# A change to a kernel

A Trainium2 kernel in Tile. Each change is traced through the code before it is run; then its result is given, and at the end why.

## The inputs

From the reference program:

~~~python
kernel_name = 'mk_decoder_postln_d2_seqx_r8_086ed8'
~~~

The reference program's inputs, by name, type and shape:

~~~text
x: float32 [32, 56, 128]
ctx_1024: float32 [32, 1500, 128]
L0_attn_wq: float32 [128, 128]
L0_attn_bq: float32 [128]
L0_attn_wk: float32 [128, 128]
L0_attn_bk: float32 [128]
L0_attn_wv: float32 [128, 128]
L0_attn_bv: float32 [128]
L0_attn_wo: float32 [128, 128]
L0_attn_bo: float32 [128]
L0_xattn_Wk: float32 [128, 128]
L0_xattn_Wv: float32 [128, 128]
L0_xattn_bv: float32 [128]
L0_xattn_Wq: float32 [128, 128]
L0_xattn_bq: float32 [128]
L0_xattn_Wo: float32 [128, 128]
L0_xattn_bo: float32 [128]
L0_ffn_w_up: float32 [8, 512, 128]
L0_ffn_w_down: float32 [8, 128, 512]
L0_ffn_b_up: float32 [8, 512]
L0_ffn_b_down: float32 [8, 128]
L0_ffn_w_router: float32 [8, 128]
L1_attn_ln_g: float32 [128]
L1_attn_ln_b: float32 [128]
L1_attn_mix_w: float32 [128, 1, 3]
L1_attn_mix_b: float32 [128]
L1_attn_Wi: float32 [128, 128]
L1_attn_bi: float32 [128]
L1_attn_Wsin: float32 [128, 32]
L1_attn_bsin: float32 [32]
L1_attn_Wd: float32 [128, 32]
L1_attn_bd: float32 [32]
L1_attn_Wsel: float32 [128, 32]
L1_attn_bsel: float32 [32]
L1_attn_Wso: float32 [32, 128]
L1_attn_bso: float32 [128]
L1_attn_Wg: float32 [128, 128]
L1_attn_bg: float32 [128]
L1_attn_Wout: float32 [128, 128]
L1_attn_bout: float32 [128]
L1_xattn_ln_gamma: float32 [128]
L1_xattn_ln_beta: float32 [128]
L1_xattn_w_q: float32 [128, 1024]
L1_xattn_w_kv: float32 [128, 2048]
L1_xattn_w_out: float32 [1024, 128]
L1_xattn_b_out: float32 [128]
L1_xattn_gate: float32 [1]
L1_ffn_shared_gate: float32 [256, 128]
L1_ffn_shared_up: float32 [256, 128]
L1_ffn_shared_down: float32 [128, 256]
L1_ffn_gate_w: float32 [8, 128, 256]
L1_ffn_up_w: float32 [8, 128, 256]
L1_ffn_down_w: float32 [8, 256, 128]
L1_ffn_router_w: float32 [8, 128]
L1_ffn_routing_bias: float32 [8]
~~~

## The kernel

This version passes the check below. Parts that the changes do not touch are left out, as marked.

~~~python
import math
from contextlib import ExitStack
import concourse.bass as bass
import concourse.tile as tile
from concourse import mybir
from concourse.masks import make_identity
from concourse._compat import with_exitstack
F32 = mybir.dt.float32
AF = mybir.ActivationFunctionType
ALU = mybir.AluOpType
AX = mybir.AxisListType
B, S, D, SK = 32, 56, 128, 1500
TP = 2 * S
NPAIR = B // 2
NJ = 2
G = 2 * NJ
T = NJ * TP
GROUPS = [[0], [1]] + [[p, p + 1] for p in range(2, NPAIR, 2)]
NG = len(GROUPS)
H0, DH0, WIN = 16, 8, 32
H1, DH1 = 16, 64
E = 8
U0, U1 = 512, 256
SD = 32
PK, CK = 125, 12
PSPLIT = 112
NS, CS = 3, 4
EPS = 1e-5
TAIL = 96
NEG = -1.0e30
SQ = [
    "wq0", "wk0", "wv0", "wo0", "xq0", "xk0", "xv0", "xo0", "wi1", "wg1", "wout1",
]
C_SIN = len(SQ) * D
C_DEC = C_SIN + SD
C_SEL = C_DEC + SD
C_R0 = C_SEL + SD
C_R1 = C_R0 + E
N_SQ = C_R1 + E
VEC = [
    "bq0", "bk0", "bv0", "xbq0", "xbv0", "lng1", "lnb1", "mixb1", "mw0", "mw1", "mw2",
    "bi1", "bg1", "bso1", "xg1", "xb1",
]
C_BUP = len(VEC)
N_VEC = C_BUP + E * U0 // D
SVEC = ["bsin1", "bdec1", "bsel1"]
ROW = ["bo0", "xbo0", "bout1", "xbo1"]
C_RB = len(ROW) * D
C_GATE = C_RB + E
N_ROW = C_GATE + 1
CYCLE = 1 / 2400
MATMUL_MIN, TRANSPOSE = 0.23, 0.145
PRE_US, POST_US, PAIR_US = 71.3, 31.0, 78.5
PROJECT_US = 3.6
BLOCKS = ((0, 512), (512, 384))
@with_exitstack
def decoder_kernel(
    ctx: ExitStack,
    tc: tile.TileContext,
    x: bass.AP,
    mem: bass.AP,
    sq_w: bass.AP,
    vecs: bass.AP,
    svecs: bass.AP,
    rows: bass.AP,
    wup0: bass.AP,
    wdn0: bass.AP,
    bdn0: bass.AP,
    wso1: bass.AP,
    heads1: bass.AP,
    shared1: bass.AP,
    gate1: bass.AP,
    up1: bass.AP,
    down1: bass.AP,
    out: bass.AP,
):
    nc = tc.nc
    PSUM = bass.MemoryType.PSUM
    P = 128
    NQ = H1 * S
    const = ctx.enter_context(tc.tile_pool(name="const", bufs=1))
    p_s = ctx.enter_context(tc.tile_pool(name="p_s", bufs=3, space=PSUM))
    p_v = ctx.enter_context(tc.tile_pool(name="p_v", bufs=2, space=PSUM))
    p_t = ctx.enter_context(tc.tile_pool(name="p_t", bufs=1, space=PSUM))
    p_f = ctx.enter_context(tc.tile_pool(name="p_f", bufs=2, space=PSUM))
    dram = ctx.enter_context(tc.tile_pool(name="dram", bufs=1, space=bass.MemoryType.DRAM))
    place = {"aside": None}
    def bank(pool, tag):
        if pool is p_f and place["aside"]:
            pool, tag = p_s, "s"
        return pool.tile([P, 512], F32, tag=tag, name=tag)
    class Aside:
        def __init__(self, parts):
            self.parts = [[t, 0] for t in parts]
            self.slots, self.turn = {}, {}
        def tile(self, shape, tag, bufs):
            n = math.prod(shape[1:])
            if tag not in self.slots:
                self.slots[tag], self.turn[tag] = [], 0
                for _ in range(bufs):
                    part = next(p for p in self.parts if p[1] + n <= p[0].shape[1])
                    self.slots[tag].append(part[0][:, part[1] : part[1] + n])
                    part[1] += n
            t = self.slots[tag][self.turn[tag]]
            self.turn[tag] = (self.turn[tag] + 1) % len(self.slots[tag])
            t = t[: shape[0]]
            if len(shape) == 3:
                t = t.rearrange("p (a b) -> p a b", a=shape[1])
            return t
    class Shelf:
        def __init__(self, name, bufs):
            self.pool, self.bufs = ctx.enter_context(tc.tile_pool(name=name, bufs=bufs)), bufs
        def tile(self, shape, dtype, tag, name, bufs=None):
            if place["aside"]:
                return place["aside"].tile(shape, tag, bufs or self.bufs)
            return self.pool.tile(shape, dtype, tag=tag, name=name, bufs=bufs or self.bufs)
    clock = {"pe": 0.0}
    def mm(ps, lhsT, rhs, start=True, stop=True):
        nc.tensor.matmul(ps, lhsT=lhsT, rhs=rhs, start=start, stop=stop)
        n = math.prod(rhs.shape[1:])
        k, m = lhsT.shape[0], math.prod(lhsT.shape[1:])
        part = 0.5 if k <= 32 else 0.25 if m <= 32 else 0.5 if m <= 64 else 1.0
        clock["pe"] += part * max(4 * n * CYCLE + 0.016, MATMUL_MIN)
    def tr(ps, in_):
        k = in_.shape[0]
        nc.tensor.transpose(ps, in_, ident[:k, :k])
        clock["pe"] += TRANSPOSE
    x_first = [const.tile([TP, D], F32, name=f"x_first{i}") for i in range(2)]
    for i, t in enumerate(x_first):
        nc.scalar.dma_start(t, x[i * TP : (i + 1) * TP, :])
    ident = const.tile([P, P], F32, name="ident")
    make_identity(nc, ident)
    sq = const.tile([P, N_SQ], F32, name="sq")
    vec = const.tile([P, N_VEC], F32, name="vec")
    nc.sync.dma_start(vec, vecs)
    nc.sync.dma_start(sq[:, : 4 * D], sq_w[:, : 4 * D])
    row = const.tile([P, N_ROW], F32, name="row")
    nc.sync.dma_start(row, rows.to_broadcast([P, N_ROW]))
    svec = const.tile([SD, len(SVEC)], F32, name="svec")
    nc.sync.dma_start(svec, svecs)
    wso = const.tile([SD, D], F32, name="wso")
    nc.sync.dma_start(wso, wso1)
    bdn = const.tile([E, D], F32, name="bdn")
    nc.sync.dma_start(bdn, bdn0)
    w_sh = const.tile([P, 3 * U1], F32, name="w_sh")
    m1 = const.tile([P, H1, D], F32, name="m1")
    n1 = const.tile([P, H1, D], F32, name="n1")
    cxN = [const.tile([PK, CK, D + 1], F32, name=f"cxN{i}") for i in range(2)]
    amN = [const.tile([PK, CK, D + 1], F32, name=f"amN{i}") for i in range(2)]
    amT = const.tile([P, CK * PK], F32, name="amT")
    memT = [dram.tile([P, CK * PK], F32, tag=f"memT{b}", name=f"memT{b}") for b in range(B)]
    qo = [const.tile([P, 2, NQ], F32, name=f"qo{i}") for i in range(3)]
    qpad0 = const.tile([P, G, 64], F32, name="qpad")
    nc.gpsimd.memset(qpad0, 0.0)
    hp0 = const.tile([P, G, S + 2], F32, name="hp")
    def load_context(t, b):
        rows_of = mem[b].rearrange("(p c) d -> p c d", p=PK)
        for lo, hi in ((0, PSPLIT), (PSPLIT, PK)):
            nc.sync.dma_start(t[lo:hi, :, :D], rows_of[lo:hi])
    def sqw(name):
        i = SQ.index(name)
        return sq[:, i * D : (i + 1) * D]
    def vcol(name):
        i = VEC.index(name)
        return vec[:, i : i + 1]
    def rowb(name):
        i = ROW.index(name)
        return row[:TP, i * D : (i + 1) * D]
    hmask = const.tile([P, H0], F32, name="hmask")
    nc.gpsimd.memset(hmask, 1.0)
    nc.gpsimd.affine_select(
        out=hmask, in_=hmask, compare_op=ALU.is_ge, fill=0.0, base=0,
        pattern=[[-DH0, H0]], channel_multiplier=1,
    )
    nc.gpsimd.affine_select(
        out=hmask, in_=hmask, compare_op=ALU.is_ge, fill=0.0, base=DH0 - 1,
        pattern=[[DH0, H0]], channel_multiplier=-1,
    )
    hmask4 = const.tile([P, 4], F32, name="hmask4")
    nc.vector.tensor_reduce(hmask4, hmask.rearrange("p (g r) -> p r g", g=4), AX.X, ALU.max)
    vmask = const.tile([TP, 2, 32], F32, name="vmask")
    nc.gpsimd.memset(vmask, 1.0)
    lower = const.tile([TP, 2, 32], F32, name="lower")
    nc.gpsimd.memset(lower, 1.0)
    for t, first in ((vmask, 0), (lower, 1)):
        for base, sign in ((-first * DH0, 1), ((first + 1) * DH0 - 1, -1)):
            nc.gpsimd.affine_select(
                out=t, in_=t, compare_op=ALU.is_ge, fill=0.0, base=base,
                pattern=[[-sign * 2 * DH0, 2], [sign, 32]], channel_multiplier=0,
            )
    for t, base, mult in ((vmask, S - 1, -1), (lower, -S, 1)):
        nc.gpsimd.affine_select(
            out=t, in_=t, compare_op=ALU.is_ge, fill=0.0, base=base,
            pattern=[[0, 2], [0, 32]], channel_multiplier=mult,
        )
    nc.gpsimd.tensor_tensor(vmask, vmask, lower, ALU.add)
    wmask = const.tile([P, S], F32, name="wmask")
    nc.gpsimd.memset(wmask, 0.0)
    for b in range(2):
        for base, step, mult in ((WIN, -1, 1), (WIN, 1, -1)):
            nc.gpsimd.affine_select(
                out=wmask[64 * b : 64 * b + 64], in_=wmask[64 * b : 64 * b + 64],
                compare_op=ALU.is_ge, fill=NEG, base=base,
                pattern=[[step, S]], channel_multiplier=mult,
            )
    eid = const.tile([TP, NJ, E], F32, name="eid")
    eid_far = const.tile([TP, NJ, E], F32, name="eid_far")
    mhalf = const.tile([P, 1], F32, name="mhalf")
    tgate = const.tile([P, 1], F32, name="tgate")
    gbias = const.tile([TP, D], F32, name="gbias")
    hbg = const.tile([P, 1], F32, name="hbg")
    hsv = const.tile([SD, len(SVEC)], F32, name="hsv")
    hwso = const.tile([SD, D], F32, name="hwso")
    def late_constants():
        for t in (*cxN, *amN):
            nc.gpsimd.memset(t[:, :, D : D + 1], 1.0)
        nc.gpsimd.iota(
            eid, pattern=[[0, NJ], [1, E]], base=0, channel_multiplier=0,
            allow_small_or_imprecise_dtypes=True,
        )
        nc.gpsimd.tensor_scalar(eid_far, eid, float(E), None, ALU.add)
        nc.gpsimd.memset(mhalf, -0.5)
        nc.scalar.activation(tgate, row[:, C_GATE : C_GATE + 1], AF.Tanh)
        nc.gpsimd.tensor_scalar(gbias, rowb("xbo1"), tgate[:TP], None, ALU.mult)
        nc.gpsimd.tensor_scalar(hbg, vcol("bg1"), 0.5, None, ALU.mult)
        nc.gpsimd.tensor_scalar(hsv, svec, 0.5, None, ALU.mult)
        nc.gpsimd.tensor_scalar(hwso, wso, 0.5, None, ALU.mult)
        nc.gpsimd.memset(hp0, 0.0)
    def fold_heads(hw):
        for dst, a, b, sc in ((m1, 0, 1, DH1**-0.5), (n1, 2, 3, 1.0)):
            for q in range(2):
                for par in range(2):
                    ps = bank(p_v, "v")
                    r0 = par * DH1
                    for i in range(4):
                        mm(
                            ps[:, i * D : (i + 1) * D],
                            hw[r0 : r0 + DH1, a, 4 * q + i, :],
                            hw[r0 : r0 + DH1, b, 4 * q + i, :],
                        )
                    nc.vector.tensor_scalar_mul(
                        dst[:, 8 * q + par : 8 * q + 8 : 2, :],
                        ps.rearrange("p (h d) -> p h d", h=4), sc,
                    )
                    yield
    sbig = ctx.enter_context(tc.tile_pool(name="sbig", bufs=1))
    mid = Shelf("mid", 1)
    work = Shelf("work", 2)
    tiny = Shelf("tiny", 4)
    wst = ctx.enter_context(tc.tile_pool(name="wst", bufs=2))
    def here(tile, tag):
        return place["aside"].tile(tile.shape, tag, 1) if place["aside"] else tile
    def contexts_0():
        return amN if place["aside"] else cxN
    def wide_tile(tag, n=T, bufs=1):
        return work.tile([P, T], F32, tag=tag, name=tag, bufs=bufs)[:, :n]
    def tok_tile(tag, bufs=2):
        return work.tile([TP, D], F32, tag=tag, name=tag, bufs=bufs)
    def big_tile(i):
        return mid.tile([P, H0 * TP], F32, tag=f"big{i}", name=f"big{i}")
    def hidden_tile():
        return mid.tile([P, U0 // D, T], F32, tag="hT", name="hT", bufs=2)
    def pair(t, j):
        return t[:, j * TP : (j + 1) * TP]
    def linear(lhsT, rhs, n, m=P):
        ps = bank(p_f, "f")
        mm(ps[:m, :n], lhsT, rhs)
        return ps[:m, :n]
    def affine(out, in_, bias, scale=1.0):
        nc.scalar.activation(out, in_, AF.Identity, bias=bias, scale=scale)
    def transposed(tiles):
        ps = bank(p_f, "f")
        for j, t in enumerate(tiles):
            tr(pair(ps, j), t)
        return ps[:, : len(tiles) * TP]
    def to_features(tiles, tag):
        t = wide_tile(tag)[:, : len(tiles) * TP]
        nc.vector.tensor_copy(t, transposed(tiles))
        return t
    def moments(r):
        st = tiny.tile([TP, 6], F32, tag="st", name="st")
        nc.vector.bn_stats(st, r)
        mv = tiny.tile([TP, 2], F32, tag="mv", name="mv", bufs=8)
        nc.vector.bn_aggr(mv, st)
        return mv
    def root(mv, mul, add):
        rs = tiny.tile([TP, 1], F32, tag="rs", name="rs", bufs=8)
        nc.vector.tensor_scalar(rs, mv[:, 1:2], mul, add, ALU.mult, ALU.add)
        nc.gpsimd.tensor_tensor(rs, rs, mhalf[:TP], ALU.pow)
        return rs
    def scaled(r, mv, rs, tag, bufs=2):
        y = tok_tile(tag, bufs)
        nc.vector.tensor_scalar(y, r, mv[:, 0:1], rs, ALU.subtract, ALU.mult)
        return y
    def measure(r):
        mv = moments(r)
        return r, mv, root(mv, 1.0, EPS)
    def normalize(r, tag, bufs=2):
        return scaled(*measure(r), tag, bufs)
    def measure_twice(r):
        mv = moments(r)
        return r, mv, root(mv, 1.0 + EPS, EPS * EPS), root(mv, 1.0, EPS)
    def normalized_twice(ms, tag, bufs=2):
        hs = [scaled(r, mv, rs, "h") for r, mv, rs, _ in ms]
        return [(scaled(r, mv, rs, tag, bufs), h) for (r, mv, _, rs), h in zip(ms, hs)]
    def plus(a, b, tag="r"):
        r = tok_tile(tag)
        nc.vector.tensor_tensor(r, a, b, ALU.add)
        return r
    def ahead(a, b, tag="res", bufs=2):
        r = tok_tile(tag, bufs)
        nc.gpsimd.tensor_tensor(r, a, b, ALU.add)
        return r
    obias = const.tile([TP, D], F32, name="obias")
    made, late = [], []
    def make_obias():
        nc.vector.tensor_tensor(
            obias, linear(vcol("bv0").to_broadcast([P, TP]), sqw("wo0"), D, TP), rowb("bo0"), ALU.add
        )
    HOP, NORM, LOAD = 2.5, 6.0, 14.0
    class Gelu(float):
        pass
    table = {"gelu": True}
    def self_attention(xs):
        nj, nt, nb = len(xs), len(xs) * TP, 2 * len(xs)
        n_s, n_t = H0 * S, H0 // 2 * P
        sa, sta = big_tile(0), big_tile(1)
        xd = sta[:, n_t : n_t + 2 * nt].rearrange("p (b r s) -> p b r s", b=nb, r=2)
        nc.vector.tensor_copy(
            xd,
            transposed(xs).rearrange("p (b s) -> p b s", b=nb)
            .unsqueeze(2).to_broadcast([P, nb, 2, S]),
        )
        xT = xd[:, :, 0, :]
# ... lines 335 to 338 left out
        yield HOP
        qpad = here(qpad0, "qpad")[:, :nb]
        kT, oT = wide_tile("kT0", nt), wide_tile("oT0", nt)
        affine(
            qpad[:, :, :S],
            linear(sqw("wq0"), xT, nt).rearrange("p (b s) -> p b s", b=nb), vcol("bq0"),
        )
        yield 0
# ... lines 347 to 349 left out
        for j in range(nj):
            v = hidden_tile().rearrange("p u t -> p (u t)")[:TP, : 2 * H0 // 2 * 32]
            v = v.rearrange("p (i r f) -> p i r f", i=8, r=2)
            ps = bank(p_f, "f")
            for b in range(2):
                xb = xd[:, 2 * j + b].rearrange("p r s -> p (r s)")
                mm(ps[:TP, b * D : (b + 1) * D], xb, sqw("wv0"))
            nc.vector.tensor_tensor(
                v,
                ps[:TP, : 2 * D].rearrange("p (i f) -> p i f", i=8)
                .unsqueeze(2).to_broadcast([TP, 8, 2, 32]),
                vmask.unsqueeze(1).to_broadcast([TP, 8, 2, 32]),
                ALU.mult,
            )
            kb = mid.tile([P, 4, TP], F32, tag="kb", name="kb", bufs=2)
            kb = kb.rearrange("p r t -> p (r t)").rearrange("p (b r k) -> p b r k", b=2, r=4)
            nc.gpsimd.tensor_tensor(
                kb,
                pair(kT, j).rearrange("p (b k) -> p b k", b=2)
                .unsqueeze(2).to_broadcast([P, 2, 4, S]),
                hmask4.unsqueeze(1).unsqueeze(3).to_broadcast([P, 2, 4, S]),
                ALU.mult,
            )
# ... lines 373 to 379 left out
        for j in range(nj):
            s = sa[:, j * n_s : (j + 1) * n_s]
            s3 = s.rearrange("p (h k) -> p h k", h=H0)
            mx = tiny.tile([P, H0], F32, tag="mx16", name="mx16")
            for q in range(2):
                pss = []
                for i in (2 * q, 2 * q + 1):
                    r = slice(32 * i, 32 * i + 32)
                    ps = bank(p_f, "f")
                    for b in range(2):
                        mm(
# ... lines 391 to 394 left out
                for i, ps in zip((2 * q, 2 * q + 1), pss):
                    nc.vector.scalar_tensor_tensor(
                        s3[:, 4 * i : 4 * i + 4, :],
                        ps[:, :w].rearrange("p (h k) -> p h k", h=4),
                        DH0**-0.5,
                        wmask.unsqueeze(1).to_broadcast([P, 4, S]),
                        ALU.mult, ALU.add,
                    )
                c = slice(8 * q, 8 * q + 8)
                nc.vector.tensor_reduce(mx[:, c], s3[:, c, :], AX.X, ALU.max)
                nc.vector.tensor_tensor(
                    s3[:, c, :], s3[:, c, :],
                    mx[:, c].unsqueeze(2).to_broadcast([P, 8, S]), ALU.subtract,
                )
                nc.scalar.activation(
# ... lines 410 to 413 left out
        for j in range(nj):
# ... lines 415 to 417 left out
            for i in range(2):
                ps = bank(p_f, "f")
                for h in range(4):
                    c = (4 * i + h) * 2 * S
                    tr(ps[:TP, h * P : (h + 1) * P], s[:, c : c + 2 * S])
                nc.scalar.copy(st[:, i * 512 : (i + 1) * 512], ps[:TP])
                yield 0
            yield HOP
            pz = bank(p_f, "f")
            for r in range(2):
                for i in range(4):
# ... lines 429 to 431 left out
                    )
            po = bank(p_f, "f")
            for b in range(2):
                for r in range(2):
# ... lines 436 to 442 left out
            rz = work.tile([P, TP], F32, tag="o0", name="o0", bufs=1)
# ... lines 444 to 457 left out
    def load_x0(pp):
        cxN = contexts_0()
        for i in range(2):
            b = 2 * pp + i
            load_context(cxN[i], b)
    def cross_attention_0(xs, g):
        nj, nt, nb = len(xs), len(xs) * TP, 2 * len(xs)
        cxN, qpad = contexts_0(), here(qpad0, "qpad")[:, :nb]
        xT = to_features(xs, "xT")
        res = [ahead(t, rowb("xbo0")) for t in xs]
# ... lines 468 to 471 left out
        nc.scalar.mul(
            qpad[:, :, :S],
            linear(sqw("xk0"), qp, nt).rearrange("p (b s) -> p b s", b=nb),
            1.0 / math.sqrt(D),
        )
        w = CS * PK
        for p in range(nj):
            cxT = [big_tile(i) for i in range(2)]
            for i in range(2):
                for k in range(NS):
                    ps = bank(p_f, "f")
                    for c in range(CS):
                        tr(ps[:, c * PK : (c + 1) * PK], cxN[i][:, k * CS + c, :D])
                    copy = nc.vector.tensor_copy if k == 1 else nc.scalar.copy
                    copy(cxT[i][:, k * w : (k + 1) * w], ps[:, :w])
                    yield 0
                nc.sync.dma_start(memT[2 * GROUPS[g][p] + i], cxT[i][:, : CK * PK])
            yield 0.4
            pr = cxT[0]
            mx = tiny.tile([P, NS], F32, tag="mx", name="mx")
            for k in range(NS):
                ps = bank(p_f, "f")
                for i in range(2):
                    mm(
                        ps[64 * i : 64 * i + 64, :w], qpad[:, 2 * p + i, :],
                        cxT[i][:, k * w : (k + 1) * w],
                    )
                nc.scalar.copy(pr[:, k * w : (k + 1) * w], ps[:, :w])
                nc.vector.tensor_reduce(
                    mx[:, k : k + 1], pr[:, k * w : (k + 1) * w], AX.X, ALU.max
                )
                yield 0
            nm = tiny.tile([P, 1], F32, tag="nm", name="nm")
            nc.vector.tensor_reduce(nm, mx, AX.X, ALU.max, negate=True)
            for k in range(NS):
                nc.scalar.activation(
                    pr[:, k * w : (k + 1) * w], pr[:, k * w : (k + 1) * w], AF.Exp, bias=nm
                )
            yield 5.0
            pt = cxT[1][:PK, : CK * P].rearrange("p (c q) -> p c q", c=CK)
            for k in range(NS):
                ps = bank(p_f, "f")
                for c in range(CS):
                    lo = (k * CS + c) * PK
                    tr(ps[:PK, c * P : (c + 1) * P], pr[:, lo : lo + PK])
                copy = nc.scalar.copy if k == 1 else nc.vector.tensor_copy
                copy(
                    pt[:, k * CS : (k + 1) * CS, :],
                    ps[:PK].rearrange("p (c q) -> p c q", c=CS),
                )
                yield 0
            yield 0.8
            po = bank(p_f, "f")
            for c in range(CK):
                for i in range(2):
# ... lines 527 to 530 left out
            rz = tiny.tile([P, 1], F32, tag="rz", name="rz")
            nc.vector.reciprocal(rz, po[:, D : D + 1])
            o = work.tile([P, D], F32, tag="ao0", name="ao0")
# ... lines 534 to 538 left out
            yield 2.5
            ps = bank(p_f, "f")
            tr(ps[:, :P], o)
            nc.vector.tensor_copy(
                pair(oT, p).rearrange("p (b s) -> p b s", b=2),
# ... lines 544 to 556 left out
    def top2(lg):
        nj = lg.shape[1]
        def col(tag):
            return tiny.tile([TP, nj], F32, tag=tag, name=tag, bufs=2)
        def all_(tag):
            return tiny.tile([TP, nj, E], F32, tag=tag, name=tag, bufs=2)
        def wide_of(c):
            return c.unsqueeze(2).to_broadcast([TP, nj, E])
        picks = []
        for n in range(2):
# ... lines 567 to 571 left out
            first = col("first")
            nc.vector.tensor_reduce(first, eq, AX.X, ALU.min)
            hot = all_(f"hot{n}")
            nc.vector.tensor_tensor(hot, eid[:, :nj], wide_of(first), ALU.is_equal)
# ... lines 576 to 581 left out
    def mix(picks, weights):
        nj = weights[0].shape[1]
        w = tiny.tile([TP, nj, E], F32, tag="wmix", name="wmix", bufs=2)
        t = tiny.tile([TP, nj, E], F32, tag="wtmp", name="wtmp", bufs=2)
        for dst, (_, hot), p in zip((w, t), picks, weights):
            nc.vector.tensor_tensor(dst, hot, p.unsqueeze(2).to_broadcast([TP, nj, E]), ALU.mult)
        nc.vector.tensor_tensor(w, w, t, ALU.add)
        return w
    def router(xT, c0, nj=NJ):
        ps = bank(p_f, "f")
        for j in range(nj):
            mm(ps[:TP, j * E : (j + 1) * E], pair(xT, j), sq[:, c0 : c0 + E])
        return ps[:TP, : nj * E].rearrange("p (j e) -> p j e", j=nj)
    def down(hT, w, nu, j):
        ps = bank(p_f, "f")
        for u in range(nu):
            mm(
                ps[:TP, :D], pair(hT[:, u, :], j), w[:, u * D : (u + 1) * D],
                start=(u == 0), stop=(u == nu - 1),
            )
        return ps[:TP, :D]
    def experts_0(xs, then=None):
        nj, nt = len(xs), len(xs) * TP
        nu = U0 // D
        def weights(e):
            wu = wst.tile([P, U0], F32, tag="w0", name="wu0", bufs=4)
            nc.sync.dma_start(wu, wup0[:, e * U0 : (e + 1) * U0])
            wd = wst.tile([P, U0], F32, tag="w0", name="wd0", bufs=4)
            nc.sync.dma_start(wd, wdn0[:, e * U0 : (e + 1) * U0])
            return wu, wd
# ... lines 612 to 614 left out
        lg = tiny.tile([TP, nj, E], F32, tag="lg", name="lg", bufs=2)
        nc.vector.tensor_copy(lg, router(xT, C_R0, nj))
        picks = top2(lg)
        p1 = tiny.tile([TP, nj], F32, tag="p1", name="p1", bufs=2)
        p2 = tiny.tile([TP, nj], F32, tag="p2", name="p2", bufs=2)
# ... lines 620 to 626 left out
        for e in range(E + 1):
            last = (ws, hT)
            if e < E:
                if e > 0:
                    ws = nxt
                if e + 1 < E:
                    nxt = weights(e + 1)
                if then and e == 5:
                    then()
                hT = hidden_tile()[:, :, :nt]
                for u0 in range(0, nu, 2):
                    yield Gelu(0)
                    ps = bank(p_f, "f")
                    for k in range(2):
                        u = u0 + k
# ... lines 642 to 648 left out
            if e == 1:
                yield 0
                wT = work.tile([E, T], F32, tag="wT", name="wT", bufs=1)[:, :nt]
                ps = bank(p_f, "f")
                for j in range(nj):
                    tr(pair(ps[:E], j), w[:, j, :])
                nc.vector.tensor_copy(wT, ps[:E, :nt])
                yield HOP
# ... lines 657 to 666 left out
    def recurrent_mixer(both):
        nj, nt, nb = len(both), len(both) * TP, 2 * len(both)
        hp = here(hp0, "hp")[:, :nb]
        res, hs = [], [h for _, h in both]
        for t, _ in both:
# ... lines 672 to 675 left out
        affine(
            hp[:, :, 1 : S + 1], transposed(hs).rearrange("p (b s) -> p b s", b=nb),
            vcol("lnb1"), vcol("lng1"),
        )
        mT = wide_tile("xT", nt)
        m3 = mT.rearrange("p (b s) -> p b s", b=nb)
        nc.vector.tensor_scalar(
            m3, hp[:, :, 0:S], vcol("mw0"), vcol("mixb1"), ALU.mult, ALU.add
# ... lines 684 to 690 left out
        def state_in(c0, scale, bias, i):
            t = small[:, i * nt : (i + 1) * nt]
            nc.scalar.activation(
                t, linear(sq[:, c0 : c0 + SD], mT, nt, SD), AF.Tanh, bias=bias[:, i : i + 1],
                scale=scale,
            )
            return t
# ... lines 698 to 708 left out
        nc.vector.tensor_scalar(dec, dec, 0.5, 0.5, ALU.mult, ALU.add)
        nc.vector.memset(dec.rearrange("p (b s) -> p b s", b=nb)[:, :, 0:1], 0.0)
        sta = xst
        nc.vector.tensor_tensor_scan(sta, dec, new, 0.0, ALU.mult, ALU.add)
# ... lines 713 to 732 left out
    def query_input(both, g):
        nt = len(both) * TP
        aside, place["aside"] = place["aside"], None
        for pp, (t, _) in zip(GROUPS[g], both):
            res1[pp] = ahead(t, gbias, "res1", 4)
        place["aside"] = aside
        hs = [h for _, h in both]
        xT = wide_tile("xT", nt)
        affine(xT, transposed(hs), vcol("xb1"), vcol("xg1"))
        return xT
    def queries_1(xT, g):
        pairs = GROUPS[g]
        nt, nb = len(pairs) * TP, 2 * len(pairs)
        while not projected(pairs[-1] - 3) or not folding.over:
            yield None
        for i in range(H1 // 2):
            ps = bank(p_f, "f")
            for k in range(2):
                mm(ps[:, k * nt : (k + 1) * nt], m1[:, 2 * i + k, :], xT)
            src = ps[:, : 2 * nt].rearrange("p (h b s) -> p b h s", h=2, b=nb)
            for j, pp in enumerate(pairs):
                dst = qo[pp % 3][:, :, 2 * i * S : (2 * i + 2) * S]
                copy = nc.scalar.copy if j else nc.vector.tensor_copy
                copy(
                    dst.rearrange("p b (h s) -> p b h s", h=2),
                    src[:, 2 * j : 2 * j + 2],
# ... lines 759 to 761 left out
    def projected(pp):
        return pp < 0 or pp in done
    def experts_1(xs):
        nu, nj = U1 // D, len(xs)
        n = nj * TP
        def weights(e):
            t = wst.tile([P, 3 * U1], F32, tag="w1", name="w1", bufs=3)
            for i, w in enumerate((gate1, up1, down1)):
                nc.sync.dma_start(t[:, i * U1 : (i + 1) * U1], w[:, e * U1 : (e + 1) * U1])
            return t
        xT = to_features(xs, "pxT")
        yield HOP
        lg = tiny.tile([TP, nj, E], F32, tag="lg", name="lg", bufs=2)
        nc.vector.tensor_tensor(
            lg, router(xT, C_R1, nj),
            row[:TP, C_RB : C_RB + E].unsqueeze(1).to_broadcast([TP, nj, E]), ALU.add,
        )
        nc.scalar.activation(lg, lg, AF.Exp, scale=-1.0)
# ... lines 780 to 782 left out
        p1 = tiny.tile([TP, nj], F32, tag="p1", name="p1", bufs=2)
        p2 = tiny.tile([TP, nj], F32, tag="p2", name="p2", bufs=2)
# ... lines 785 to 793 left out
        for e in range(E + 2):
            last = (ws, hT)
            if e <= E:
# ... lines 797 to 800 left out
                hT = mid.tile([P, nu, T], F32, tag="h1", name="h1", bufs=2)[:, :, :n]
                pg, pu = bank(p_f, "f"), bank(p_f, "f")
                for ps, lo in ((pg, 0), (pu, U1)):
                    for u in range(nu):
                        c = lo + u * D
                        mm(ps[:, u * n : (u + 1) * n], ws[:, c : c + D], xT)
                th = mid.tile([P, nu * T], F32, tag="th", name="th")[:, : nu * n]
# ... lines 808 to 833 left out
    def load_x(g):
        xs = []
        for pp in GROUPS[g]:
            t = tok_tile("xin", 4)
            nc.sync.dma_start(t, x[pp * TP : (pp + 1) * TP, :])
            xs.append(t)
        return xs
    xin = {}
    def behind_experts(acc, g):
        xs = yield from recurrent_mixer(
            normalized_twice([measure_twice(a) for a in acc], "y")
        )
        xT = query_input(xs, g)
        yield HOP
        yield from queries_1(xT, g)
    def pre(g):
        xs = xin.pop(g)
        if g + 1 < NG:
            xin[g + 1] = load_x(g + 1)
        xs = yield from self_attention(xs)
        xs = yield from cross_attention_0(xs, g)
        acc = yield from experts_0(xs)
        yield NORM
        yield from behind_experts(acc, g)
    crossed, early = {}, {}
    def opening(g):
        xs = [x_first[g]]
        load_x0(GROUPS[g][0])
        yield 0
        xs = yield from self_attention(xs)
        crossed[g] = yield from cross_attention_0(xs, g)
        if g == 0:
            while len(crossed) < 2:
                yield None
            early["acc"] = yield from experts_0(
                crossed[0] + crossed[1], lambda: (load_attended_T(0), load_attended(0))
            )
        while "acc" not in early:
            yield None
        yield from behind_experts(early["acc"][g : g + 1], g)
    attended = set()
    def post(k):
        xs, t0 = [], k * T
        for pp in (2 * k, 2 * k + 1):
            while pp not in attended:
                yield None
            yield HOP
            ps = bank(p_f, "f")
            for h in range(H1):
                mm(
                    ps[:, :TP], n1[:, h, :], qo[pp % 3][:, :, h * S : (h + 1) * S],
                    start=(h == 0), stop=(h == H1 - 1),
                )
            yT = work.tile([P, TP], F32, tag="yT", name="yT")
            nc.vector.tensor_copy(yT, ps[:, :TP])
            done.add(pp)
            yield HOP
            ps = bank(p_f, "f")
            tr(ps[:TP, :D], yT)
            r = tok_tile("pr")
            nc.vector.scalar_tensor_tensor(
                r, ps[:TP, :D], tgate[:TP], res1.pop(pp), ALU.mult, ALU.add
            )
            xs.append(normalize(r, "py", 4))
            if pp % 2 == 0 and k + 1 < NPAIR // 2:
                continue
            yield NORM
            for y in (yield from experts_1(xs)):
                nc.sync.dma_start(out[t0 : t0 + TP, :], y)
                t0 += TP
            xs = []
    def attention():
        blocks = [(b, q0, n) for b in range(B) for q0, n in BLOCKS]
        prev = None
        old = None
        tail = []
        for i in range(len(blocks) + 2):
            cur = None
            if i < len(blocks):
                b, q0, n = blocks[i]
                if q0 == 0:
                    if b % 2 == 0 and any(b // 2 == pairs[0] for pairs in GROUPS):
                        yield ("need", b // 2)
                s = sbig.tile([P, CK, n], F32, tag=f"s{n}", name=f"s{n}")[:PK]
                m4 = mid.tile([P, 2, 512], F32, tag="m", name="m")[:, :, :n]
                nc.gpsimd.memset(m4[TAIL:, 0, :], NEG)
                m = m4[:PK]
                qT = qo[(b // 2) % 3][:, b % 2, q0 : q0 + n]
                cur = (b, q0, n, s)
                for c in range(CK):
                    ps = bank(p_s, "s")
                    mm(ps[:PK, :n], amT[:, c * PK : (c + 1) * PK], qT)
                    nc.scalar.copy(s[:, c, :], ps[:PK, :n])
                    if c % 2 == 1 and 1 < c < CK - 2:
                        a = s[:, 0:2, :] if c == 3 else m
                        nc.vector.tensor_tensor(m, a, s[:, c - 1 : c + 1, :], ALU.max)
                        if c == CK - 3:
                            nc.vector.tensor_tensor(m[:, 0, :], m[:, 0, :], m[:, 1, :], ALU.max)
                    elif c >= CK - 2:
                        nc.vector.tensor_tensor(m[:, 0, :], m[:, 0, :], s[:, c, :], ALU.max)
                    if c % 2 == 0 and tail:
                        tail.pop(0)()
                    if not tail:
                        table["gelu"] = True
                    if c == 5 and old is not None:
                        outputs(old)
                        old = None
                    if c % 2:
                        yield 0
                if q0 and b + 1 < B:
                    load_attended_T(b + 1)
            elif old is not None:
                outputs(old)
                old = None
            for f in tail:
                f()
            tail = []
            if cur:
                nm = maxima(cur, m4)
            os = []
            nt = prev[2] // P if prev else 0
            for t in range(max(nt, 2)):
                if t < nt:
                    po = values(prev, t)
                    for k in range(3):
                        next(po)
                        if t == 1 and k == 2 and cur:
                            table["gelu"] = False
                            nb = spread(cur, nm)
                            tail = probabilities(cur, nb)
                            for f in tail[:1]:
                                f()
                            tail = tail[1:]
                        yield 0
                    os.append(next(po))
                elif t == 1 and cur:
                    yield 2.0
                    nb = spread(cur, nm)
                    tail = probabilities(cur, nb)
                if t >= 2 and tail:
                    tail.pop(0)()
            if prev:
                old = (prev, os)
            if cur and cur[1] == 0 and cur[0] + 1 < B:
                load_attended(cur[0] + 1)
            prev = cur
    def load_attended(b):
        load_context(amN[b % 2], b)
    def load_attended_T(b):
        nc.sync.dma_start(amT, memT[b])
    def maxima(blk, m):
        n = blk[2]
        nc.vector.transpose(
            m[:, 1, :].rearrange("p (g i) -> p g i", i=32),
            m[:, 0, :].rearrange("p (g j) -> p g j", j=32),
        )
        up = tiny.tile([P, 16], F32, tag="up", name="up", bufs=2)[:, : n // 32]
        nc.vector.tensor_reduce(
            up, m[:, 1, :].rearrange("p (g i) -> p g i", i=32), AX.X, ALU.max, negate=True
        )
        two = tiny.tile([64, 16], F32, tag="two", name="two", bufs=2)[:, : n // 32]
        nc.vector.tensor_tensor(two, up[:64], up[64:], ALU.min)
        nm = tiny.tile([P, 4], F32, tag="nm1", name="nm1", bufs=2)
        for r in range(4):
            nc.vector.tensor_tensor(
                nm[32 * r : 32 * r + 32, : n // P], two[:32, r::4], two[32:, r::4], ALU.min
            )
        return nm
    def spread(blk, nm):
        n = blk[2]
        ps = bank(p_t, "t")
        for t in range(n // P):
            tr(ps[:PK, t * P : (t + 1) * P], nm[:, t : t + 1].to_broadcast([P, PK]))
        nb = mid.tile([PK, 512], F32, tag="nb", name="nb")[:, :n]
        nc.scalar.copy(nb, ps[:PK, :n])
        return nb
    def probabilities(blk, nb):
        _, _, n, s = blk
        def part(k):
            c = s[:, 3 * k : 3 * k + 3, :]
            nc.vector.tensor_tensor(
                c, c, nb.unsqueeze(1).to_broadcast([PK, 3, n]), ALU.add
            )
            nc.scalar.activation(c, c, AF.Exp)
        return [lambda k=k: part(k) for k in range(4)]
    def values(blk, t):
        b, _, _, s = blk
        po = bank(p_v, "v")
        for c in range(CK):
            mm(
                po[:, : D + 1], s[:, c, t * P : (t + 1) * P], amN[b % 2][:, c, :],
                start=(c == 0), stop=(c == CK - 1),
            )
            if c % 4 == 3:
                yield
        rz = tiny.tile([P, 1], F32, tag="rz1", name="rz1")
        nc.vector.reciprocal(rz, po[:, D : D + 1])
        o = work.tile([P, D], F32, tag="ao", name="ao", bufs=5)
        nc.scalar.activation(o, po[:, :D], AF.Copy, scale=rz)
        yield o
    def outputs(old):
        (b, q0, n, _), os = old
        ps = bank(p_t, "t")
        for t, o in enumerate(os):
            tr(ps[:, t * P : (t + 1) * P], o)
        nc.vector.tensor_copy(qo[(b // 2) % 3][:, b % 2, q0 : q0 + n], ps[:, :n])
        if q0 and b % 2:
            attended.add(b // 2)
    class Thread:
        def __init__(self, gen, aside=None):
            self.gen, self.spent, self.at, self.over = gen, 0.0, 0.0, False
            self.aside, self.gelu = aside, False
        def step(self):
            t0 = clock["pe"]
            place["aside"] = self.aside
            try:
                lat = next(self.gen)
            except StopIteration:
                lat, self.over = 0, True
            place["aside"] = None
            self.spent += clock["pe"] - t0
            self.at = clock["pe"] + (lat or 0)
            self.gelu = isinstance(lat, Gelu)
            return lat is not None
        def drain(self, *others):
            while not self.over:
                if not self.step():
                    for o in others:
                        if not o.over:
                            o.step()
    flat = sbig.tile([P, CK, 512], F32, tag="s512", name="s512")
    flat = flat.rearrange("p c n -> p (c n)")
    room = sbig.tile([P, CK, 384], F32, tag="s384", name="s384")
    n_hw = 4 * H1 // 2 * D
    hw = flat[:, :n_hw].rearrange("p (a i d) -> p a i d", a=4, i=H1 // 2)
    spare = mid.tile([P, 2, 512], F32, tag="m", name="m")
    folding = Thread(fold_heads(hw))
    aside = Aside([
        spare.rearrange("p c n -> p (c n)"), qo[2].rearrange("p b n -> p (b n)"),
        flat[:, n_hw:], room.rearrange("p c n -> p (c n)"),
    ])
    for lo, hi in ((4 * D, 8 * D), (8 * D, N_SQ)):
        nc.sync.dma_start(sq[:, lo:hi], sq_w[:, lo:hi])
    leader, follower = Thread(opening(0)), Thread(opening(1), aside)
    leader.step()
    follower.step()
    nc.sync.dma_start(hw, heads1)
    nc.sync.dma_start(w_sh, shared1)
    place["aside"] = aside
    nc.gpsimd.memset(here(qpad0, "qpad"), 0.0)
    nc.gpsimd.memset(here(hp0, "hp"), 0.0)
    place["aside"] = None
    n = 0
    while not (leader.over and follower.over):
        for t, at in ((leader, 0), (folding, 0), (follower, 6)):
            if n >= at and not t.over and (t is not folding or "acc" in early):
                t.step()
        n += 1
    load_x0(GROUPS[2][0])
    xin[2] = load_x(2)
    pres = [Thread(pre(g)) for g in range(NG)]
    posts = [Thread(post(k)) for k in range(NPAIR // 2)]
    pres[0].over = pres[1].over = True
    main = Thread(attention())
    def until(th, us):
        while not th.over and th.at <= clock["pe"] and th.spent < us:
            if th.gelu and not table["gelu"] and th.spent > us - 5.0:
                break
            if not th.step():
                break
    def finish(th):
        while not th.over:
            if not th.step():
                for i, o in enumerate([o for o in posts if not o.over][:2]):
                    if i == 0 or o.spent < PROJECT_US:
                        o.step()
    while not main.over:
        c0, got = clock["pe"], None
        try:
            got = next(main.gen)
        except StopIteration:
            main.over = True
        main.spent += clock["pe"] - c0
        if got and isinstance(got, tuple):
            for g, pairs in enumerate(GROUPS):
                if pairs[0] <= got[1]:
# ... lines 1120 to 1128 left out
        if k is not None:
# ... lines 1130 to 1132 left out
            until(posts[k], due)
            if k + 1 < len(posts) and at >= 2 * k + 3:
                until(posts[k + 1], PROJECT_US)
    for th in posts:
# ... lines 1137 to 1141 left out
    def units(w):
        e, u, d = w.shape
        return w.reshape(e, u // D, D, d).transpose(2, 0, 1, 3).reshape(D, -1)
    def heads(w):
        return w.reshape(H1 // 2, 2 * DH1, D).transpose(1, 0, 2)
# ... lines 1147 to 1201 left out
def kernel(**inputs):
# ... lines 1203 to 1206 left out
    for name, a in _packed(inputs).items():
        arrays[f"in_{name}_dram"] = a
        args.append(nc.dram_tensor(f"in_{name}_dram", a.shape, F32, kind="ExternalInput").ap())
    args.append(nc.dram_tensor("out_0_dram", (B * S, D), F32, kind="ExternalOutput").ap())
# ... lines 1211 to 1215 left out
~~~

## The check

Each version is built for the chip and then run in the instruction-level simulator with its race detector on. The run must end, and the outputs must be finite and agree with the reference within bounds. A version can fail by a data race, a semaphore race, a deadlock, NaN or inf, wrong values, a read of memory that it has not written, or a refusal by the build. The simulator fills memory that was never written with NaN and refuses most reads of bytes that still belong to an earlier tile. Tile gives a tile its slot at its first write; tiles of one tag take their slots in the order in which the code first writes them, while other ready work may be reordered; a deadlock over slots is found when the kernel is built.

## Change 1, to the kernel above

~~~diff
--- before.py
+++ after.py
@@ -26,6 +26,7 @@
 PSPLIT = 112
 NS, CS = 3, 4
 EPS = 1e-5
+STORE_AT, SPREAD_AT, FIRST_AT = (0, 1), (1, 1), (2, 0)
 TAIL = 96
 NEG = -1.0e30
 SQ = [
@@ -957,9 +958,12 @@
                     po = values(prev, t)
                     for k in range(3):
                         next(po)
-                        if t == 1 and k == 2 and cur:
+                        if cur and (t, k) == STORE_AT:
+                            nm = store_maxima(cur, nm)
+                        if cur and (t, k) == SPREAD_AT:
+                            nb = spread(cur, nm)
+                        if cur and (t, k) == FIRST_AT:
                             table["gelu"] = False
-                            nb = spread(cur, nm)
                             tail = probabilities(cur, nb)
                             for f in tail[:1]:
                                 f()
@@ -968,7 +972,7 @@
                     os.append(next(po))
                 elif t == 1 and cur:
                     yield 2.0
-                    nb = spread(cur, nm)
+                    nb = spread(cur, store_maxima(cur, nm))
                     tail = probabilities(cur, nb)
                 if t >= 2 and tail:
                     tail.pop(0)()
@@ -993,19 +997,22 @@
         )
         two = tiny.tile([64, 16], F32, tag="two", name="two", bufs=2)[:, : n // 32]
         nc.vector.tensor_tensor(two, up[:64], up[64:], ALU.min)
-        nm = tiny.tile([P, 4], F32, tag="nm1", name="nm1", bufs=2)
-        for r in range(4):
-            nc.vector.tensor_tensor(
-                nm[32 * r : 32 * r + 32, : n // P], two[:32, r::4], two[32:, r::4], ALU.min
-            )
-        return nm
-    def spread(blk, nm):
+        one = tiny.tile([32, 32], F32, tag="one", name="one", bufs=2)
+        nc.vector.tensor_tensor(one[:, : n // 32], two[:32], two[32:], ALU.min)
+        line = tiny.tile([32, 32], F32, tag="line", name="line", bufs=2)
+        nc.vector.transpose(line, one)
+        return line
+    def store_maxima(blk, line):
         n = blk[2]
-        ps = bank(p_t, "t")
-        for t in range(n // P):
-            tr(ps[:PK, t * P : (t + 1) * P], nm[:, t : t + 1].to_broadcast([P, PK]))
+        md = dram.tile([16, 32], F32, tag="md", name="md", bufs=4)[: n // 32]
+        nc.scalar.dma_start(md, line[: n // 32])
+        return md
+    def spread(blk, md):
+        n = blk[2]
         nb = mid.tile([PK, 512], F32, tag="nb", name="nb")[:, :n]
-        nc.scalar.copy(nb, ps[:PK, :n])
+        nc.scalar.dma_start(
+            nb, md.rearrange("a b -> (a b)").unsqueeze(0).to_broadcast([PK, n])
+        )
         return nb
     def probabilities(blk, nb):
         _, _, n, s = blk
~~~

### Trace

1. The diff, hunk by hunk.
- Hunk 1 adds `STORE_AT, SPREAD_AT, FIRST_AT = (0, 1), (1, 1), (2, 0)`, positions (t, k) in the `values` loop.
- Hunk 2 calls `store_maxima` at (0, 1), `spread` at (1, 1), and moves `probabilities` with its first part from (1, 2) to (2, 0).
- Hunk 3, the branch for `nt == 0`, becomes `spread(cur, store_maxima(cur, nm))`.
- Hunk 4 drops tag `nm1` and the PE transposes into `p_t`. It adds SBUF tiles `one` and `line`, [32, 32] fp32, `bufs=2`; a DVE transpose `line <- one`; a DRAM tile `md` [16, 32], `bufs=4`; a store on the ACT queue; and a broadcast load into `nb` on the ACT queue in place of `nc.scalar.copy`.

2. Are the three positions reached on every trip? `nt = prev[2] // P`, with `BLOCKS = ((0, 512), (512, 384))`.
- i = 0: prev is None, nt = 0, t runs 0..1, and the `elif t == 1 and cur` branch does store, spread and probabilities.
- i = 1: cur has n = 384, prev has n = 512, nt = 4, so (0, 1), (1, 1) and (2, 0) all occur.
- i = 2: cur has n = 512, prev has n = 384, nt = 3, t = 0..2, and (2, 0) still exists.
- i = 63 matches i = 1. At i = 64 and 65 cur is None and all three branches are skipped.
- `nm` is rebound to `md` at (0, 1), after `nm = maxima(cur, m4)`, and `nb` is bound at (1, 1) before its use at (2, 0). No name is read unbound.

3. Do all four parts of `probabilities` still run before `values` reads `s`? At (2, 0) part 0 runs and three remain. `if t >= 2 and tail: tail.pop(0)()` fires after t = 2, and after t = 3 when nt = 4. The rest go in the next trip at `c % 2 == 0`, and `for f in tail: f()` flushes anything left ahead of `values(prev, t)`. The count per trip equals the old one: one part inline, then the same pops. The last block, i = 63, runs part 0 and two pops, and its part 3 is flushed at i = 64.

4. Which bytes of `one` are written? The only writer is `nc.vector.tensor_tensor(one[:, : n // 32], two[:32], two[32:], ALU.min)`.
- For n = 512, n // 32 = 16: columns 0..15, bytes 0..63 of a 128-byte row.
- For n = 384, n // 32 = 12: columns 0..11, bytes 0..47.
- No memset of `one` appears in the diff, and the name is new, so nothing else writes under it. Columns 16..31, or 12..31, stay unwritten in every allocation.

5. Which bytes of `one` are read? The next DVE instruction is `nc.vector.transpose(line, one)`, with no slice: 32 partitions by 32 columns. The Trainium skill, "VectorE: DVE Perf Modes", states that the DVE transpose works on 32×32 blocks, so the whole block is the operand.
- i = 0, first slot of tag `one`, n = 512: the transpose reads columns 16..31, which this tile never wrote. They hold never-written memory.
- i = 1, second slot, n = 384: columns 12..31 are read unwritten.
- i = 2, first slot again, a new tile: columns 0..15 are rewritten, and columns 16..31 are still not this tile's.
- i = 3, second slot: columns 12..31 again lack a write by this tile.

Could `place["aside"]` supply a written region instead? `main.gen` is advanced with `next(main.gen)` while `place["aside"]` is None, so `Shelf.tile` goes to the pool. The contrast in the passing code is the other transpose in `maxima`: its input `m[:, 0, :]` has PK = 125 written rows, and `nc.gpsimd.memset(m4[TAIL:, 0, :], NEG)` covers rows 96..127 so that the whole operand is written. The new transpose has no such cover. The read of unwritten bytes occurs on the first block and on every schedule.

6. Does the unwritten part reach an output? The transpose sends column g of `one` to row g of `line`. The unwritten columns become rows 16..31, or 12..31. `nc.scalar.dma_start(md, line[: n // 32])` reads rows 0..15 or 0..11 only. The NaN fill therefore stays in rows of `line` that nobody reads, and the outputs would be finite if the read were let through. The fault lies in the read of step 5, with NaN carried into `line` as its only consequence.

7. Is the layout right otherwise? After the first transpose, `m[32r + j, 1, 32g + i]` holds the value for key row 32r + i and query 32g + j. `up[32r + j, g]` is the negated maximum over i. `two` folds quadrants 0 with 2 and 1 with 3, and `one[j, g]` folds the remaining two: the negated maximum for query 32g + j. Then `line[g, j]` and `md[g, j]` flatten by `"a b -> (a b)"` to index 32g + j, the query index. `nb[p, q]` receives the value for query q on all 125 partitions, which is what `part(k)` adds. The slice `[: n // 32]` takes leading rows, so the flattened range is contiguous: 512 or 384 elements, equal to n.

8. Is the new `tensor_tensor` legal, and can it hang? Its inputs `two[:32]` and `two[32:]` start in quadrants 0 and 1. The Trainium skill, "VectorE: DVE Perf Modes", warns that such an instruction can hang with a later unheld Vector instruction that reads the same quadrant through the second read interface. Tile makes those later DVE instructions wait outside `tile_critical`, and this code has no critical section. Four such instructions become one. The following transpose reads `one` and so waits on it as a read after write. The same page notes that the compiler back end refuses differing start partitions; the removed lines used the same start partitions 0 and 32 and were built, and the change alters only the columns read and the output.

9. Are the two DMAs ordered? The Trainium skill, "DMA: Bandwidth & Descriptors", states that two DMAs on one queue are not ordered and that the completion semaphore is needed. `md` is a pool tile written by the store and read by the load, so Tile tracks the read after write, as for `memT`. That page also permits a repeating source; the destination `nb` names each element once. Both are plain fp32 copies between SBUF and DRAM, legal on the ACT queue. The load is 125 rows of at most 2048 bytes, far below the descriptor limit.

10. Slots and removed waits. `nb` has one slot in `mid`. Its load for block i needs the parts of block i − 1 finished; those are written earlier in program order (step 3) and their DVE adds do not depend on the load. `line` is written in `maxima` and read at (0, 1) of the same trip, so two slots suffice. With `spread` off `p_t`, only `outputs` uses that bank, which removes waits and adds none. SBUF grows by 512 bytes per partition for `one` and `line`, less `nm1`; the total cannot be formed from the printed lines.

11. Weighing. Control flow, layout, DMA order and slots close in steps 2, 3, 7, 9 and 10. The certain fault is `nc.vector.transpose(line, one)` reading columns 16..31 of `one` at i = 0, which no instruction wrote. It comes before either new DMA runs. The less likely outcomes are a NaN report at `line`, or a pass if the read is tolerated, since step 6 shows the outputs unaffected. The forecast is failure by a read of memory never written.

Verdict before the run: it reads memory that it has not written, or goes out of bounds (chance of passing: 14 in 100).

### Result

The version read memory that it had not written, or went out of bounds.

~~~text
RuntimeError: Attempt to read data for sbuf tensor one_1293 (id: 157) accessed memory that's partially uninitialized
~~~

## Trying a fix

Step 5 found it: tensor `one_1293` is the tile `one`, whose columns from `n // 32` upward are unwritten when `nc.vector.transpose(line, one)` reads all 32. The repair must write those columns before the transpose. `line`, `md` and `nb` show no such gap.

~~~diff
--- before.py
+++ after.py
@@ -999,4 +999,5 @@
         nc.vector.tensor_tensor(two, up[:64], up[64:], ALU.min)
         one = tiny.tile([32, 32], F32, tag="one", name="one", bufs=2)
+        nc.vector.memset(one[:, n // 32 :], 0.0)
         nc.vector.tensor_tensor(one[:, : n // 32], two[:32], two[32:], ALU.min)
         line = tiny.tile([32, 32], F32, tag="line", name="line", bufs=2)
~~~

The memset covers columns 16..31 or 12..31 and `tensor_tensor` the rest, so all 32 columns are written. The zeros end in rows of `line` that the store skips. No space is added and the slots stay the same. The remaining risk is a fault that this stop hid: the DRAM round trip through `md`, its broadcast load, or an ordering on the scalar queue. The layout and dependencies look right, so a pass is likely. Chance of passing: 88 in 100.

The patched version passed the check.

The run confirms that writing columns `n // 32` to 31 before the transpose cures the refused read, with the patched version not run on a chip. It does not prove the new DMAs or their positions one by one. The stored values stay as they were, no part of the change is given up, and the cost is one small memset per block.

## Why change 1 failed

The deciding rule comes from the message: a VectorE read of a tile, such as this transpose's, is refused when any of its bytes is unwritten, here even though nothing uses what those bytes become. The lines removed from `maxima` had no such gap, because they read `two[:32, r::4]` and `two[32:, r::4]`, sliced to the columns that hold data. They never handed a whole 32×32 block to `nc.vector.transpose`.

The code settles that only the checker objects: unwritten columns become rows of `line` beyond `line[: n // 32]`, which the store never reads (not run on a chip). The memset therefore changes no stored value and only quiets the check.

The trace in hindsight. Step 5 decided it, on the widths counted in step 4. The result settles the doubt of step 11: the read is refused, so neither a NaN report at `line` nor a tolerated read follows. Step 8 rested partly on the removed lines having been built with start partitions 0 and 32; the check of the patched version took the new line too, although "VectorE: DVE Perf Modes" says the compiler back end refuses differing start partitions. Step 10 could not form a space total; the pass shows that the new tiles fit. That pass also bears out steps 7 and 9 as far as the check reaches.

To carry over. When an instruction, such as `nc.vector.transpose` here, reads more of a tile than a written slice such as `[:, : n // 32]`, compare the written range with the read range for every block size. A rotating pool tile needs the remainder written in each allocation, while a `const` tile needs it written once.
